# A change to a kernel

A Trainium2 kernel in raw Bass. Each change is traced through the code before it is run; then its result is given, and at the end why.

## The inputs

From the reference program:

~~~python
kernel_name = 'mk_vit_tower_postln_d1_tok_img256_r4_991035'
~~~

The reference program's inputs, by name, type and shape:

~~~text
x: float32 [16, 3, 128, 128]
L0_tok_conv_w: float32 [64, 3, 16, 16]
L0_tok_conv_b: float32 [64]
L0_tok_ln_w: float32 [64]
L0_tok_ln_b: float32 [64]
L0_tok_qkv_w: float32 [192, 64]
L0_tok_qkv_b: float32 [192]
L0_tok_proj_w: float32 [64, 64]
L0_tok_proj_b: float32 [64]
L0_tok_ff_w1: float32 [256, 64]
L0_tok_ff_b1: float32 [256]
L0_tok_ff_w2: float32 [64, 256]
L0_tok_ff_b2: float32 [64]
L0_attn_Wq: float32 [64, 64]
L0_attn_bq: float32 [64]
L0_attn_Wk: float32 [64, 64]
L0_attn_bk: float32 [64]
L0_attn_Wv: float32 [64, 64]
L0_attn_bv: float32 [64]
L0_attn_beta: float32 [2]
L0_ffn_ln1_w: float32 [64]
L0_ffn_ln2_w: float32 [64]
L0_ffn_wq: float32 [64, 64]
L0_ffn_wk: float32 [32, 64]
L0_ffn_wv: float32 [32, 64]
L0_ffn_wo: float32 [64, 64]
L0_ffn_router_w: float32 [8, 64]
L0_ffn_w1: float32 [8, 170, 64]
L0_ffn_w2: float32 [8, 64, 170]
L0_ffn_w3: float32 [8, 170, 64]
~~~

## The kernel

This version passes the check below. Parts that the changes do not touch are left out, as marked.

~~~python
import math
from contextlib import ExitStack
import concourse.bass as bass
from concourse import mybir
ALU = mybir.AluOpType
ACT = mybir.ActivationFunctionType
AX = mybir.AxisListType.X
F32 = mybir.dt.float32
F32R = mybir.dt.float32r
BF16 = mybir.dt.bfloat16
P = 128
B, C, IMG, PATCH = 16, 3, 128, 16
GRID = IMG // PATCH
N = GRID * GRID
D = 64
HALF = 64
COLS = B * N * D // P
HC = COLS // 2
KCH = C * PATCH * PATCH // P
W8 = B // 2
HEADS, HD = 8, 8
SLOTS = HEADS // 2
FF = 256
FH, FHD, FKV = 4, 16, 2
NE, HID = 8, 170
REST = HID - P
PER_REST = P // REST
RESTS = -(-NE // PER_REST)
CH = RESTS + NE
# ... lines 30 to 34 left out
DOWN_AT = [D * n for n in range(CH + 1)]
# ... lines 36 to 42 left out
PACK_C = dict(aq=P, ak=P, av=P, centring=P, abq=1, abk=1, abv=D, beta=2, cosines=2 * N,
              fq=P, fq_turned=P, fk=P, fk_turned=P, fv=2 * FKV * FHD, fo=P, router=NE, rope_cos=N, rope_sin=N,
# ... lines 45 to 56 left out
def build(nc, x0, x1, pack_a, pack_b, pack_c, pack_d, pack_e, out):
    with ExitStack() as ctx:
        def sb(name, shape, dt=F32):
            return ctx.enter_context(nc.sbuf_tensor(name, shape, dt))
        made = {}
        def sem(name):
            if name not in made:
                made[name] = ctx.enter_context(nc.semaphore(name))
            return made[name]
        idle_bf = sb("idle_bf", [P, 512], BF16)
        PS = ctx.enter_context(nc.psum_tensor("PS", [P, 8, 512], F32))
# ... lines 68 to 73 left out
        down_w = sb("down_w", [P, DOWN_AT[CH]])
        def a(name):
            return A[:, columns(PACK_A, name)]
        def b(name):
            return Bp[:, columns(PACK_B, name)]
        def c(name):
            return Cp[:, columns(PACK_C, name)]
# ... lines 81 to 87 left out
        means = sb("means", [P, DOWN_AT[CH] // D])
# ... lines 89 to 98 left out
        pos_b = sb("pos_b", [P, N])
        proj_bias = sb("proj_bias", [P, 1])
        h0 = sb("h0", [P, COLS])
        hidden = shared_f[:, :].rearrange("q (m s c) -> q m s c", m=2, s=2)
        f1 = sb("f1", [P, COLS])
        h2 = sb("h2", [P, COLS])
        h3 = sb("h3", [P, COLS])
# ... lines 106 to 113 left out
        attended = sb("attended", [P, COLS])
        bias = sb("bias", [P, N])
        q2_bias = sb("q2_bias", [P, 1])
# ... lines 117 to 127 left out
        h4 = sb("h4", [P, COLS])
        h4n = kf
        h4f = h0
# ... lines 131 to 135 left out
        causal_bf = sb("causal_bf", [P, 8 * N], BF16)
        ident_bf = sb("ident_bf", [P, P], BF16)
        attended3 = attended
        h5 = f1
        h45 = attended
        h5n = normed
        parts = sb("parts", [P, W8, 2, N])
        xf = sb("xf", [P, 2, 2, HC], F32R)
# ... lines 144 to 163 left out
        def const(value):
            n = CONSTS.index(value)
            return consts[:, n:n + 1]
# ... lines 167 to 172 stand in the diff
            return t[:, g * HC:(g + 1) * HC]
        def vo_part(h2, p, g):
            return vo[HALF * h2:HALF * h2 + HALF, p, 4 * g:4 * g + 4, :, h2, 0:HD]
        def vo3_part(h2, p, g):
            return vo3[HALF * h2:HALF * h2 + HALF, p, 4 * g:4 * g + 4, :, h2, 0:FHD]
# ... lines 178 to 186 left out
        REST_BANKS = (4, 7)
        HIGH_AFTER = 1
        PARTS_AT = 5
# ... lines 190 to 195 stand in the diff
        @block.sync
        def _(sp):
# ... lines 198 to 204 left out
            sp.dma_start(Cp[:, :], pack_c).then_inc(sem("pack_c_loaded"), 16)
            sp.dma_start(down_w[:, :], pack_e).then_inc(sem("down_w_loaded"), 16)
# ... lines 207 to 213 left out
        def _(pe):
            mm, tp = nc.tensor.matmul, nc.tensor.transpose
            ident = a("ident")
            def stay_awake(n, bank, cols=512):
                for _ in range(n):
                    mm(PS[:, bank, 0:cols], idle_bf[:, 0:P], idle_bf[:, 0:cols], start=True, stop=True)
            def conv_products(g, n):
                pe.wait_ge(sem(f"x_loaded{g}_{n}"), 16)
                piece = x1_sb if g else x0_sb
                for k in range(2):
                    for s in range(2):
                        m = mm(PS[HALF * s:HALF * s + HALF, 4 + g, 0:HC], x0_sb[:, n, PAIR + k * D:PAIR + (k + 1) * D],
# ... lines 226 to 232 stand in the diff
                    t = mm(PS[:, CENTRED_BANKS[g], (u % 2) * P:(u % 2 + 1) * P], emb[:, u * P:(u + 1) * P], a("centring"),
                           start=True, stop=True)
# ... lines 235 to 240 left out
            def ffn_up(name, src, u_banks, g):
                pe.wait_ge(sem(name + "_in"), g + 1)
                for m in range(2):
                    for s in range(2):
                        r = slice(HALF * s, HALF * s + HALF)
                        t = mm(PS[:, u_banks[g] + s, m * HC:(m + 1) * HC], b("ff1")[r, m * P:(m + 1) * P],
                               src[r, g * HC:(g + 1) * HC], start=True, stop=True)
                t.then_inc(sem(name + "_up"), 1)
            def ffn_down(name, g, bank):
                for m in range(2):
                    pe.wait_ge(sem(name + "_gelu"), 2 * g + m + 1)
                    for s in range(2):
                        r = slice(HALF * s, HALF * s + HALF)
                        t = mm(PS[r, bank, 0:HC], b("ff2")[:, m * D:(m + 1) * D],
                               hidden[:, m, s, g * HC:(g + 1) * HC], start=(m == 0), stop=(m == 1))
                t.then_inc(sem(name + "_down"), 1)
            def values(src, w, wide, bank, g):
                for u in (2 * g, 2 * g + 1):
                    at = (u % 2) * 2 * wide
                    t = mm(PS[:, bank, at:at + 2 * wide], src[:, u * P:(u + 1) * P], w, start=True, stop=True)
# ... lines 261 to 267 stand in the diff
                values(f1, b("wv"), D, 4 + g, g).then_inc(sem("v1_mm"), 1)
            def scores1(w):
# ... lines 270 to 280 left out
            def turn1(w):
# ... lines 282 to 284 left out
                if w >= 2:
                    pe.wait_ge(sem("att1_probs"), w - 1)
# ... lines 287 to 289 left out
            def mix1(w):
# ... lines 291 to 293 left out
                pe.wait_ge(sem("att1_probs"), w + 1)
# ... lines 295 to 302 left out
                t.then_inc(sem("att1_mixed"), 1)
            def mixed_to_features(name, bank, g):
                pe.wait_ge(sem(name + "_divided"), g + 1)
                for k in range(2):
                    t = tp(PS[:, bank, k * P:(k + 1) * P], s2[:, (2 * g + k) * P:(2 * g + k + 1) * P], ident)
                t.then_inc(sem(name + "_back"), 1)
            def project1(g):
# ... lines 310 to 316 stand in the diff
            conv_products(0, 1)
            stay_awake(1, 3)
            conv_products(0, 2)
            stay_awake(2, 3, 256)
# ... lines 321 to 327 left out
            ffn_up("ffn1", h0, (0, 2), 0)
            centre_embedding(1)
            mm(PS[:, 2, 0:1], b("proj"), b("bv"), start=True, stop=True).then_inc(sem("proj_bv"), 1)
            ffn_down("ffn1", 0, FFN1_BANKS[0])
            stay_awake(1, 3)
# ... lines 333 to 339 stand in the diff
            ffn_down("ffn1", 1, FFN1_BANKS[1])
            scores1(1)
# ... lines 342 to 346 left out
            turn1(1)
            for w in range(3, W8):
# ... lines 349 to 382 stand in the diff
                        r = slice(HALF * s, HALF * s + HALF)
                        t = mm(PS[r, 4 * g, (w % 4) * N:(w % 4 + 1) * N], q2[r, w * N:(w + 1) * N],
                               k2[r, w * N:(w + 1) * N], start=False, stop=True, skip_group_check=True)
                t.then_inc(sem("att2_scores"), 1)
            def values2(g):
                for u in (2 * g, 2 * g + 1):
                    t = mm(PS[:, 4 * g + 2, (u % 2) * HC:(u % 2 + 1) * HC], h3[:, u * P:(u + 1) * P], values_and_centring,
                           start=True, stop=True)
                t.then_inc(sem("v2_mm"), 1)
            def mix2(g):
                pe.wait_ge(sem("v2_ready"), g + 1)
                pe.wait_ge(sem("att2_probs"), g + 1)
                for u in (2 * g, 2 * g + 1):
                    for s in range(2):
                        for p in range(2):
                            r = slice(HALF * p, HALF * p + HALF)
                            at = ((u % 2) * 2 + s) * (D + 1)
# ... lines 400 to 422 stand in the diff
            turn_h4(1)
            turned_pair(0, ("fq", "fq_turned"))
# ... lines 425 to 431 stand in the diff
                    for s in range(2):
                        rows = slice(HALF * s + 32 * hg, HALF * s + 32 * hg + 32)
                        t = mm(PS[HALF * s:HALF * s + HALF, 4 * g + hg, (w % 4) * P:(w % 4 + 1) * P],
                               q3[rows, w * N:(w + 1) * N], k3_heads[rows, w].rearrange("q h n -> q (h n)"),
                               start=False, stop=True, skip_group_check=True)
# ... lines 437 to 444 left out
            def mix3(i):
# ... lines 446 to 450 left out
                for k in range(2):
                    for s in range(2):
                        for p in range(2):
                            of, w = 2 * k + p, 4 * g + 2 * k + p
                            at = ((2 * k + s) * FKV + ch) * wide
                            t = mm(PS[HALF * p:HALF * p + HALF, 3 + 4 * g, at:at + wide],
                                   probs[:, i % 2, of * P + s * HALF:of * P + (s + 1) * HALF],
# ... lines 458 to 466 stand in the diff
                pe.wait_ge(sem("att3_ready"), g + 1)
                for u in (2 * g, 2 * g + 1):
                    t = mm(PS[:, 4 * g, (u % 2) * P:(u % 2 + 1) * P], attended3[:, u * P:(u + 1) * P], c("fo"),
                           start=False, stop=True, skip_group_check=True)
# ... lines 471 to 565 left out
            pe.wait_ge(sem("masks_made"), 3)
# ... lines 567 to 608 left out
        def _(act):
            f = nc.scalar.activation
            def bring_table(func):
                f(table_use[:, :], const(1.0), func)
# ... lines 613 to 617 left out
            def gelus(name, u_banks, g, between=None):
                act.wait_ge(sem(name + "_up"), g + 1)
                for m in range(2):
                    if m == 1 and between:
                        between()
# ... lines 623 to 635 stand in the diff
            f(std[:, 0:4], sq_sums[:, 0:4], ACT.Sqrt, scale=1.0 / D, bias=const(EPS)).then_inc(sem("ln0_std"), 1)
            bring_table(ACT.Gelu_apprx_tanh)
# ... lines 638 to 644 stand in the diff
                    t = f(q_groups[:, 4 * g:4 * g + 4, h, :], PS[:, QKV_AT[g][0][0], 0:HC].rearrange("q (w n) -> q w n", n=N), ACT.Identity,
                          scale=b("group_mask")[:, h:h + 1], bias=b("bq")[:, h:h + 1])
                t.then_inc(sem("q1_act"), 1)
            def last_slot1(g):
                act.wait_ge(sem("kf_ready"), g + 1)
                f(k_slots[:, 4 * g:4 * g + 4, SLOTS - 1, :], half(kf, g).rearrange("q (w n) -> q w n", n=N), ACT.Copy,
                  scale=b("slot_mask")[:, SLOTS - 1:SLOTS]).then_inc(sem("k1_act"), 1)
# ... lines 652 to 659 left out
            act.wait_ge(sem("vo_set"), 3)
            values1(0)
# ... lines 662 to 669 stand in the diff
                    act.wait_ge(sem("att1_mixed"), w - 1)
                f(probs[:, w % 2, :], PS[:, w % 2, :], ACT.Exp, scale=scale1).then_inc(sem("att1_probs"), 1)
                if w == 0:
                    queries1(1)
                if w == 1:
# ... lines 675 to 686 stand in the diff
                    .then_inc(sem("q2_act"), 1)
            for g in range(2):
# ... lines 689 to 692 left out
            for g in range(2):
                act.wait_ge(sem("ln1_in"), g + 1)
                f(half(squares, g), half(sum2, g), ACT.Square).then_inc(sem("ln1_squared"), 1)
                at = slice(4 * g, 4 * g + 4)
                act.wait_ge(sem("ln1_sq_sum"), g + 1)
                f(std_rms[:, at], sq_sums[:, at], ACT.Sqrt, scale=(1.0 + EPS_RMS) / D, bias=const(EPS_RMS * EPS))\
# ... lines 699 to 705 stand in the diff
                act.wait_ge(sem("kr_ready"), g + 1)
                for h in range(2):
                    t = f(k3_heads[:, 4 * g:4 * g + 4, h, :], half(kr, g).rearrange("q (w n) -> q w n", n=N),
                          ACT.Copy, scale=c("fhead_mask")[:, h:h + 1])
# ... lines 710 to 719 left out
            def probabilities3(i):
# ... lines 721 to 723 left out
                f(probs[:, i % 2, :], PS[:, 2 + 4 * (i % 2), :], ACT.Exp, scale=scale3).then_inc(sem("att3_probs"), 1)
# ... lines 725 to 751 left out
            for n in range(2 * CH):
# ... lines 753 to 767 left out
                if n == ROUTE_TURN - 1:
                    act.wait_ge(sem("routes_turned"), 1)
                    f(route_rows[:, :], PS[:, ROUTED_BANK, :], ACT.Copy).then_inc(sem("route_rows_made"), 1)
            for e in range(NE):
# ... lines 772 to 774 left out
                f(spread_w[:, e % 4, :], PS[:, SPREAD_BANKS[e], :], ACT.Copy).then_inc(sem("routes_out"), 1)
            for g in range(2):
# ... lines 777 to 779 left out
                f(half(squares, g), half(h6, g), ACT.Square).then_inc(sem("lnf_squared"), 1)
            roots("lnf", std, 1.0 / D, EPS)
            rows = out.rearrange("(s u p) n d -> s (p n) u d", s=2, p=2)
            for g in range(2):
                act.wait_ge(sem("out_normed"), g + 1)
                act.dma_start(rows[1][:, 2 * g:2 * g + 2], tiles(out_sb).rearrange("q (u s) d -> q u s d", s=2)[:, 2 * g:2 * g + 2, 1])\
                    .then_inc(sem("stored"), 16)
# ... lines 787 to 796 stand in the diff
            for h2_ in range(2):
                pool.wait_ge(sem("vo_set"), h2_ + 1)
                g_.memset(vo[HALF * h2_:HALF * h2_ + HALF, :, :, :, h2_, HD:HD + 1], 1.0).then_inc(sem("vo_set"), 1)
            pool.wait_ge(sem("vo_set"), 3)
            g_.memset(vo3[:, :, :, :, :, :], 0.0).then_inc(sem("vo_set"), 1)
            for h2_ in range(2):
                pool.wait_ge(sem("vo_set"), h2_ + 4)
                g_.memset(vo3[HALF * h2_:HALF * h2_ + HALF, :, :, :, h2_, FHD:FHD + 1], 1.0).then_inc(sem("vo_set"), 1)
            pool.wait_ge(sem("vo_set"), 6)
            pool.wait_ge(sem("ln0_sq_sum"), 2)
            g_.tensor_scalar(std[:, 4:8], sq_sums[:, 4:8], 1.0 / D, EPS, ALU.mult, ALU.add).then_inc(sem("variance"), 1)
            pool.wait_ge(sem("variance"), 1)
            g_.tensor_tensor(rstd[:, 4:8], std[:, 4:8], minus_half[:, 4:8], ALU.pow).then_inc(sem("ln0_rstd"), 1)
            pool.wait_ge(sem("pack_a_loaded"), 16)
            pool.wait_ge(sem("pack_c_loaded"), 16)
            g_.tensor_scalar(router_s[:, :], c("router"), a("ln2"), None, ALU.mult).then_inc(sem("router_made"), 1)
            pool.wait_ge(sem("router_made"), 1)
            g_.tensor_copy(router_parts[:, 0], router_s[:, :]).then_inc(sem("router_made"), 1)
            pool.wait_ge(sem("router_made"), 2)
            g_.tensor_tensor(router_parts[:, 1], router_s[:, :], router_parts[:, 0].bitcast(F32),
                             ALU.subtract).then_inc(sem("router_made"), 1)
# ... lines 818 to 823 stand in the diff
            g_.tensor_tensor(rstd[:, :], std[:, :], minus_half[:, :], ALU.pow).then_inc(sem("ln1_rstd"), 2)
# ... lines 825 to 830 stand in the diff
                g_.tensor_scalar(std_rms[:, at], sq_sums[:, at], EPS_RMS, None, ALU.add).then_inc(sem("variance"), 1)
                pool.wait_ge(sem("variance"), 3 + g)
                g_.tensor_tensor(rstd_rms[:, at], std_rms[:, at], minus_half[:, at], ALU.pow).then_inc(sem("rms2_rstd"), 1)
            g_.tensor_copy(pick_rest[:, :, :].rearrange("k t (n j) -> k (t n) j", n=PER_REST),
                           c("pick_rest").unsqueeze(2).to_broadcast([P, 2 * RESTS * PER_REST, REST]))
            g_.tensor_copy(pick[:, :, :].rearrange("k e (s d) -> k e s d", d=D),
                           c("pick").rearrange("k (e s) -> k e s", s=2).unsqueeze(3).to_broadcast([P, NE, 2, D]))\
                .then_inc(sem("masks_made"), 1)
            def pair(dst, x0, x1, op):
# ... lines 840 to 844 left out
            pair("shift", "logits", spread("top"), ALU.subtract).then_inc(sem("logits_read"), 1)
            pool.wait_ge(routed, 3)
            pair("below1", "rank1", spread("first_rank"), ALU.subtract).then_inc(helped, 1)
            pool.wait_ge(sem("router_silu"), 2)
            pool.wait_ge(routed, 4)
            pair("minus_exp", "silu_minus", small["over_plus"][:, :, :], ALU.mult).then_inc(helped, 1)
# ... lines 851 to 857 left out
            pair("weights", "chosen", spread("rtotal"), ALU.mult).then_inc(helped, 1)
# ... lines 859 to 861 left out
            g_.tensor_copy(route_parts[:, :, :, 0, :].bitcast(F32R), four).then_inc(helped, 1)
            pool.wait_ge(helped, 7)
            g_.tensor_tensor(route_parts[:, :, :, 1, :], four, route_parts[:, :, :, 0, :], ALU.subtract).then_inc(sem("route_split"), 1)
            def sum_pair(dst, other):
                g_.tensor_tensor(product[:, dst], product[:, dst], product[:, other], ALU.add).then_inc(sem("pairs_summed"), 1)
# ... lines 867 to 874 left out
            sum_pair(0, 4)
        @block.vector
# ... lines 877 to 886 stand in the diff
                block_sums(name, w, n)
                return less_means(name, w, n)
            def sum_squares(name, g):
                ve.wait_ge(sem(name + "_squared"), g + 1)
                v.reduce_sum(sq_sums[:, 4 * g:4 * g + 4], tiles(squares)[:, 4 * g:4 * g + 4], AX)\
                    .then_inc(sem(name + "_sq_sum"), 1)
            def invert(name, g, dst, src):
                ts = slice(4 * g, 4 * g + 4)
                ve.wait_ge(sem(name + "_std"), g + 1)
                v.reciprocal(dst[:, ts], src[:, ts]).then_inc(sem(name + "_rstd"), 1)
            def scale(name, g, dst, src, by):
                ts = slice(4 * g, 4 * g + 4)
# ... lines 899 to 901 left out
            def normalised0(g):
                ts = slice(4 * g, 4 * g + 4)
                ve.wait_ge(sem("ln0_rstd"), g + 1)
                v.tensor_tensor(tiles(normed)[:, ts], PS[:, CENTRED_BANKS[g], 0:HC].rearrange("q (t d) -> q t d", d=D),
                                rstd[:, ts].unsqueeze(2).to_broadcast([P, 4, D]), ALU.mult).then_inc(sem("ln0_normed"), 1)
            def place0(g):
                ve.wait_ge(sem("emb_turned"), g + 1)
                v.scalar_tensor_tensor(out=half(h0, g).rearrange("q (w n) -> q w n", n=N),
                                       in0=PS[:, 4 + g, 0:HC].rearrange("q (w n) -> q w n", n=N), scalar=a("ln_w"),
                                       in1=pos_b[:, :].unsqueeze(1).to_broadcast([P, W8 // 2, N]),
                                       op0=ALU.mult, op1=ALU.add).then_inc(sem("ffn1_in"), 1)
            def centre_values2():
# ... lines 914 to 926 stand in the diff
                if g == 1:
                    ve.wait_ge(sem("v1_mm"), 2)
                v.tensor_scalar(half(kf, g), PS[:, bank, at:at + HC], b("bk"), None, ALU.add).then_inc(sem("kf_ready"), 1)
# ... lines 930 to 941 left out
            def shift(name, rows, n):
# ... lines 943 to 946 left out
                v.reduce_max(tops, rows, AX).then_inc(sem(name + "_top"), 1)
# ... lines 948 to 951 left out
            def divide(name, bank, g, heads, size):
                ve.wait_ge(sem(name + "_mixed"), (4 if name == "att1" else 2) * (g + 1))
                mix = PS[:, bank, 0:4 * heads * (size + 1)].rearrange("q (w h d) -> q w h d", w=4, h=heads)
                rec = r1[:, 4 * g:4 * g + 4, 0:heads]
                v.reciprocal(rec, mix[:, :, :, size]).then_inc(sem(name + "_recip"), 1)
                ve.wait_ge(sem(name + "_recip"), g + 1)
                v.tensor_tensor(on[:, 4 * g:4 * g + 4, :].rearrange("q w (h d) -> q w h d", h=heads), mix[:, :, :, 0:size],
# ... lines 959 to 976 stand in the diff
            first_slots1(0, range(3))
            for w in range(W8):
                bank = SCORE_BANKS[w % 2]
                shift("att1", PS[:, bank:bank + 2, 0:HC].rearrange("q b (h n) -> q b h n", n=N), w)
# ... lines 981 to 983 left out
                if w == 2:
                    keys1(1)
# ... lines 986 to 1020 stand in the diff
                ve.wait_ge(sem("att2_scores"), g + 1)
                v.reduce_max(s2_top[:, ts], rows, AX).then_inc(sem("att2_top"), 1)
                ve.wait_ge(sem("att2_top"), g + 1)
                v.tensor_tensor(tiles(s2_shift)[:, ts], rows, s2_top[:, ts].unsqueeze(2).to_broadcast([P, 4, N]),
                                ALU.subtract).then_inc(sem("att2_shifted"), 1)
            for g in range(2):
                ve.wait_ge(sem("v2_mm"), g + 1)
                v.tensor_tensor(v2[:, 4 * g:4 * g + 4, 0:D].rearrange("q (u s) d -> q u s d", s=2),
                                two_products(g, 0).rearrange("q u (s d) -> q u s d", s=2),
                                c("abv").unsqueeze(1).unsqueeze(1).to_broadcast([P, 2, 2, D]), ALU.add).then_inc(sem("v2_ready"), 1)
            def divide2(g):
                ts = slice(4 * g, 4 * g + 4)
                mixed2 = PS[:, 4 * g + 3, 0:4 * (D + 1)].rearrange("q (t d) -> q t d", d=D + 1)
                ve.wait_ge(sem("att2_mixed"), g + 1)
                v.reciprocal(r2[:, ts], mixed2[:, :, D]).then_inc(sem("att2_recip"), 1)
                ve.wait_ge(sem("att2_recip"), g + 1)
                v.tensor_tensor(tiles(o2)[:, ts], mixed2[:, :, 0:D], r2[:, ts].unsqueeze(2).to_broadcast([P, 4, D]),
                                ALU.mult).then_inc(sem("o2_ready"), 1)
            def residual2(g):
                ve.wait_ge(sem("o2_ready"), g + 1)
                v.tensor_tensor(half(sum2, g).rearrange("q (u c) -> q u c", u=2), two_products(g, 1),
                                half(o2, g).rearrange("q (u c) -> q u c", u=2), ALU.add).then_inc(sem("ln1_in"), 1)
            def normalised1(g):
                invert("rms1", g, rstd_rms, std_rms)
                scale("rms1", g, h4n, sum2, rstd_rms).then_inc(sem("h4n_ready"), 1)
# ... lines 1046 to 1053 left out
            cos = c("rope_cos").unsqueeze(1).to_broadcast([P, 4, N])
            sin = c("rope_sin").unsqueeze(1).to_broadcast([P, 4, N])
            for g in range(2):
                cols = slice(g * HC, (g + 1) * HC)
# ... lines 1058 to 1064 stand in the diff
                        t.then_inc(sem("rope_k"), 1)
                        ve.wait_ge(sem("rope_k"), g + 1)
                        v.tensor_tensor(half(kr, g), rope[:, 0, cols], rope[:, 1, cols], ALU.add).then_inc(sem("kr_ready"), 1)
                t.then_inc(sem("rope_q"), 1)
            def shift3(i):
                g, hg = i // 2, i % 2
                shift("att3", PS[:, 4 * g + hg, :].rearrange("q (b h n) -> q b h n", b=2, n=N), i)
            def normalised(g):
                ts = slice(4 * g, 4 * g + 4)
                ve.wait_ge(sem("rms2_rstd"), g + 1)
                v.tensor_tensor(tiles(h5n)[:, ts], PS[:, 4 * g, 0:HC].rearrange("q (t d) -> q t d", d=D),
                                rstd_rms[:, ts].unsqueeze(2).to_broadcast([P, 4, D]), ALU.mult).then_inc(sem("rms2_normed"), 1)
            def low_part(g):
                ts = slice(4 * g, 4 * g + 4)
# ... lines 1079 to 1081 left out
            def turned_copy(g):
                ve.wait_ge(sem("parts_turned"), g + 1)
                v.tensor_copy(xf[:, g, 0, :], PS[:, TURNED_BANKS[0][g], 0:HC]).then_inc(sem("xf_ready0"), 1)
            def residual(g):
                v.tensor_tensor(half(h45, g), PS[:, 4 * g, 0:HC], half(h4, g), ALU.add).then_inc(sem("h45_ready"), 1)
# ... lines 1087 to 1098 stand in the diff
            turned_copy(0)
            sum_squares("rms2", 1)
            residual(0)
# ... lines 1102 to 1112 left out
            for n in range(2 * CH):
# ... lines 1114 to 1116 left out
                v.tensor_tensor(hh[:, ch, :, g * HC:(g + 1) * HC], PS[:, UP_BANKS[n % UPBUF][1], :].rearrange("q (s c) -> q s c", s=2),
                                gate[:, n % UPBUF, :].rearrange("q (s c) -> q s c", s=2), ALU.mult).then_inc(sem("hh_ready"), 1)
# ... lines 1119 to 1148 left out
                if n == ROUTE_AT + 7:
                    ve.wait_ge(helped, 3)
                    v.scalar_tensor_tensor(out=small["rank2"][:, :, :], in0=small["more"][:, :, :], scalar=0.0, in1=rank,
                                           op0=ALU.is_equal, op1=ALU.mult).then_inc(routed, 1)
# ... lines 1153 to 1156 left out
                if n == ROUTE_AT + 9:
                    ve.wait_ge(helped, 5)
                    v.scalar_tensor_tensor(out=small["chosen"][:, :, :], in0=small["below"][:, :, :], scalar=0.0,
                                           in1=small["minus_exp"][:, :, :], op0=ALU.is_equal, op1=ALU.mult).then_inc(routed, 1)
                    ve.wait_ge(routed, 10)
                    sum_of("total", "chosen").then_inc(routed, 1)
                if n == ROUTE_AT + 10:
                    ve.wait_ge(routed, 11)
                    v.scalar_tensor_tensor(out=few["total_eps"][:, :], in0=few["sum"][:, :], scalar=1e-9, in1=few["total"][:, :],
                                           op0=ALU.mult, op1=ALU.add).then_inc(routed, 1)
                    ve.wait_ge(routed, 12)
                    v.reciprocal(few["rtotal"][:, :], few["total_eps"][:, :]).then_inc(routed, 1)
# ... lines 1169 to 1181 stand in the diff
                v.tensor_tensor(hh[0:used, t // 2, t % 2, :], PS[0:used, REST_SPREAD_BANKS[t], :], hh[0:used, t // 2, t % 2, :], ALU.mult)\
                    .then_inc(sem("rest_weighted"), 1)
            for t in range(4):
                weight_rest(t)
            for e in range(NE):
# ... lines 1187 to 1193 left out
                if e == 5:
                    ve.wait_ge(sem("expert_weighted"), 6)
                    v.tensor_tensor(product[:, 4], product[:, 4], product[:, 5], ALU.add).then_inc(sem("experts_summed"), 1)
            ve.wait_ge(sem("expert_weighted"), NE)
            v.tensor_tensor(summed[:, :], product[:, 6], product[:, 7], ALU.add).then_inc(sem("experts_summed"), 1)
            ve.wait_ge(sem("experts_summed"), 2)
            ve.wait_ge(sem("pairs_summed"), 4)
            v.tensor_tensor(summed[:, :], summed[:, :], product[:, 0], ALU.add).then_inc(sem("experts_summed"), 1)
            ve.wait_ge(sem("experts_summed"), 3)
            def total_of(g):
                ve.wait_ge(sem("rest_mm"), g + 1)
                v.tensor_tensor(half(total, g), half(PS[:, REST_BANKS[g], :], g), half(summed, g), ALU.add)\
# ... lines 1206 to 1212 stand in the diff
            residual_of(0)
            residual_of(1)
            for g in range(2):
                sum_squares("lnf", g)
            for g in range(2):
                invert("lnf", g, rstd, std)
                ts = slice(4 * g, 4 * g + 4)
                ve.wait_ge(sem("lnf_rstd"), g + 1)
                v.tensor_tensor(tiles(out_sb)[:, ts], tiles(h6)[:, ts],
                                rstd[:, ts].unsqueeze(2).to_broadcast([P, 4, D]), ALU.mult).then_inc(sem("out_normed"), 1)
def layouts(np, t):
# ... lines 1224 to 1241 left out
    pos = np.arange(N, dtype=np.float32)[:, None]
# ... lines 1243 to 1247 left out
    pack_a = pack(PACK_A, dict(
        ident=np.eye(P, dtype=np.float32), conv_b=col(w("L0_tok_conv_b")),
# ... lines 1250 to 1264 left out
    cosines = np.concatenate([np.cos(two_pi * dist / np.float32(period)) for period in (24.0, 720.0)], axis=1)
# ... lines 1266 to 1275 left out
    pack_c = pack(PACK_C, dict(
        aq=diag(w("L0_attn_Wq").T), ak=diag(w("L0_attn_Wk").T), av=diag(w("L0_attn_Wv").T),
        centring=np.kron(np.eye(2), np.eye(D) - 1.0 / D).astype(np.float32),
        abq=col(w("L0_attn_bq")), abk=col(w("L0_attn_bk")), abv=row(w("L0_attn_bv")), beta=row(w("L0_attn_beta")),
        cosines=both(cosines.astype(np.float32)),
        fq=diag(wq.reshape(D, D).T), fq_turned=diag(wq[:, turned].reshape(D, D).T),
# ... lines 1282 to 1291 left out
    down = np.zeros((P, DOWN_AT[CH]), np.float32)
# ... lines 1293 to 1316 left out
~~~

## The check

Each version is built for the chip and then run in the instruction-level simulator with its race detector on. The run must end, and the outputs must be finite and agree with the reference within bounds. A version can fail by a data race, a semaphore race, a deadlock, NaN or inf, wrong values, a read of memory that it has not written, or a refusal by the build. The simulator fills memory that was never written with NaN and refuses most reads of bytes that still belong to an earlier tile.

## Change 1, to the kernel above

~~~diff
--- before.py
+++ after.py
@@ -167,6 +167,8 @@
         values_and_centring = Cp[:, columns(PACK_C, "av").start:columns(PACK_C, "centring").stop]
         def two_products(g, k):
             return PS[:, 4 * g + 2, :].rearrange("q (u k c) -> q u k c", u=2, k=2)[:, :, k]
+        ident_r = sb("ident_r", [P, P], F32R)
+        bias_parts = sb("bias_parts", [P, 2, N], F32R)
         def tiles(t):
             return t[:, :].rearrange("q (t d) -> q t d", d=D)
         def half(t, g):
@@ -190,6 +192,7 @@
         ROUTE_AT = 6
         ROUTE_TURN = 2 * CH - 2
         CENTRED_BANKS = (6, 7)
+        TURNED_PAIR_BANKS = ((2, 6), (4, 5))
         QKV_AT = (((0, 0), (1, 0), (4, 0)), ((1, 0), (5, HC), (5, 0)))
         FFN1_BANKS = (6, 1)
         block = ctx.enter_context(nc.Block())
@@ -226,7 +229,7 @@
                                piece[:, n, (2 * k + s) * HC:(2 * k + s + 1) * HC],
                                start=(n == 0 and k == 0), stop=(n == KCH // 2 - 1 and k == 1))
                 if n == KCH // 2 - 1:
-                    m.then_inc(sem(f"conv_summed{g}"), 1)
+                    m.then_inc(sem("conv_summed"), 1)
             def centre_embedding(g):
                 pe.wait_ge(sem(f"emb_ready{g}"), 1)
                 for u in (2 * g, 2 * g + 1):
@@ -261,7 +264,7 @@
                 return t
             def queries_keys1(g):
                 (q_bank, q_at), (k_bank, k_at), _ = QKV_AT[g]
-                pe.wait_ge(sem(f"f1_ready{g}"), 1)
+                pe.wait_ge(sem("f1_ready"), g + 1)
                 mm(PS[:, q_bank, q_at:q_at + HC], b("wq"), half(f1, g), start=True, stop=True).then_inc(sem("q1_mm"), 1)
                 mm(PS[:, k_bank, k_at:k_at + HC], b("wk"), half(f1, g), start=True, stop=True).then_inc(sem("k1_mm"), 1)
             def values1(g):
@@ -310,7 +313,7 @@
                 pe.wait_ge(sem("att1_ready"), g + 1)
                 mm(PS[:, 2 + g, 0:HC], b("proj"), half(attended, g),
                    start=True, stop=True).then_inc(sem("proj_mm"), 1)
-            pe.wait_ge(sem("idle_made"), 1)
+            pe.wait_ge(sem("set_up"), 1)
             stay_awake(7, 3)
             conv_products(0, 0)
             stay_awake(1, 3)
@@ -333,7 +336,7 @@
             queries_keys1(0)
             turn_embedding(1)
             values1(0)
-            pe.wait_ge(sem("proj_bias_made"), 1)
+            pe.wait_ge(sem("biases_made"), 2)
             ffn_up("ffn1", h0, (0, 2), 1)
             pe.wait_ge(sem("vo_set"), 3)
             scores1(0)
@@ -349,34 +352,31 @@
                 scores1(w)
                 turn1(w - 1)
                 mix1(w - 2)
+            mixed_to_features("att1", 0, 0)
             turn1(W8 - 1)
             mix1(W8 - 2)
-            mixed_to_features("att1", 0, 0)
             mix1(W8 - 1)
             project1(0)
+            stay_awake(1, 7)
             mixed_to_features("att1", 1, 1)
-            stay_awake(1, 7)
+            ffn_up("ffn2", h2, (4, 2), 0)
             project1(1)
-            ffn_up("ffn2", h2, (4, 0), 0)
-            ffn_up("ffn2", h2, (4, 0), 1)
-            for g in range(2):
-                ffn_down("ffn2", g, 6 + g)
+            ffn_down("ffn2", 0, 6)
+            ffn_up("ffn2", h2, (4, 2), 1)
+            def queries_keys2(g):
+                pe.wait_ge(sem("h3_ready"), g + 1)
+                mm(PS[:, 4 * g, 0:HC], c("aq"), half(h3, g), start=True, stop=True).then_inc(sem("q2_mm"), 1)
+                mm(PS[:, 4 * g + 1, 0:HC], c("ak"), half(h3, g), start=True, stop=True).then_inc(sem("k2_mm"), 1)
             def turn2(g):
                 pe.wait_ge(sem("att2_shifted"), g + 1)
                 for u in (2 * g, 2 * g + 1):
                     t = tp(PS[:, 4 * g + 1, (u % 2) * P:(u % 2 + 1) * P], s2_shift[:, u * P:(u + 1) * P], ident)
                 t.then_inc(sem("att2_turned"), 1)
-            pe.wait_ge(sem("pack_c_loaded"), 16)
-            for g in range(2):
-                pe.wait_ge(sem("h3_ready"), g + 1)
-                cols = slice(g * HC, (g + 1) * HC)
-                mm(PS[:, 4 * g, 0:HC], c("aq"), h3[:, cols], start=True, stop=True).then_inc(sem("q2_mm"), 1)
-                mm(PS[:, 4 * g + 1, 0:HC], c("ak"), h3[:, cols], start=True, stop=True).then_inc(sem("k2_mm"), 1)
-            pe.wait_ge(sem("bias_made"), 2)
-            for g in range(2):
+            def scores2(g):
                 pe.wait_ge(sem("q2_act"), g + 1)
-                mm(PS[:, 4 * g, 0:HC].rearrange("q (w n) -> q w n", n=N), ident, bias[:, :].unsqueeze(1).to_broadcast([P, 4, N]),
-                   start=True, stop=True, skip_group_check=True)
+                for n in range(2):
+                    mm(PS[:, 4 * g, 0:HC].rearrange("q (w n) -> q w n", n=N), ident_r[:, :],
+                       bias_parts[:, n].unsqueeze(1).to_broadcast([P, 4, N]), start=(n == 0), stop=(n == 1), skip_group_check=True)
                 pe.wait_ge(sem("k2_dve"), g + 1)
                 for w in range(4 * g, 4 * g + 4):
                     for s in range(2):
@@ -400,23 +400,35 @@
                             t = mm(PS[r, 4 * g + 3, at:at + D + 1], p2[r, u, s * HALF:(s + 1) * HALF],
                                    v2[r, 2 * u + s, :], start=True, stop=True)
                 t.then_inc(sem("att2_mixed"), 1)
-            turn2(0)
+            def open_scores3(i):
+                mm(PS[:, 4 * (i // 2) + i % 2, :], ident_bf[:, :], causal_bf[:, :], start=True, stop=True, skip_group_check=True)
+            pe.wait_ge(sem("pack_c_loaded"), 16)
+            queries_keys2(0)
+            ffn_down("ffn2", 1, 7)
+            pe.wait_ge(sem("bias_step"), 4)
+            scores2(0)
+            queries_keys2(1)
             pe.wait_ge(sem("v2_centred"), 2)
             values2(0)
+            scores2(1)
+            turn2(0)
+            values2(1)
             turn2(1)
-            values2(1)
             mix2(0)
             mix2(1)
-            stay_awake(6, 1)
+            pe.wait_ge(sem("masks_made"), 2)
+            open_scores3(0)
+            open_scores3(1)
+            stay_awake(4, 5)
             def turn_h4(g):
                 pe.wait_ge(sem("h4n_ready"), g + 1)
                 for u in (2 * g, 2 * g + 1):
-                    t = tp(PS[:, 4 * g, (u % 2) * P:(u % 2 + 1) * P], h4n[:, u * P:(u + 1) * P], ident)
+                    t = tp(PS[:, 3 + 4 * g, (u % 2) * P:(u % 2 + 1) * P], h4n[:, u * P:(u + 1) * P], ident)
                 t.then_inc(sem("h4_turned"), 1)
             def turned_pair(g, pair):
                 pe.wait_ge(sem("h4f_ready"), g + 1)
                 for n, name in enumerate(pair):
-                    t = mm(PS[:, 1 + 4 * g + (pair[0] == "fq"), n * HC:(n + 1) * HC], c(name), half(h4f, g), start=True, stop=True)
+                    t = mm(PS[:, TURNED_PAIR_BANKS[g][pair[0] == "fq"], n * HC:(n + 1) * HC], c(name), half(h4f, g), start=True, stop=True)
                 t.then_inc(sem("qk3_mm"), 1)
             turn_h4(0)
             turned_pair(0, ("fk", "fk_turned"))
@@ -425,7 +437,8 @@
             turned_pair(1, ("fk", "fk_turned"))
             turned_pair(1, ("fq", "fq_turned"))
             def scores3(g, hg):
-                mm(PS[:, 4 * g + hg, :], ident_bf[:, :], causal_bf[:, :], start=True, stop=True, skip_group_check=True)
+                if g == 1:
+                    open_scores3(2 + hg)
                 pe.wait_ge(sem("q3_ready"), g + 1)
                 pe.wait_ge(sem("k3_ready"), g + 1)
                 for w in range(4 * g, 4 * g + 4):
@@ -458,9 +471,9 @@
                                    vo3[:, p, (w // 2) * 2 + s, ch].rearrange("q e d -> q (e d)"), start=True, stop=True)
                 t.then_inc(sem("att3_mixed"), 1)
             def open3(g):
-                pe.wait_ge(sem("h4_ready"), g + 1)
-                mm(PS[:, 4 * g, 0:HC], ident, half(h4, g), start=True, stop=True, skip_group_check=True)
-            pe.wait_ge(sem("masks_made"), 2)
+                pe.wait_ge(sem("h4_split"), 2 * (g + 1))
+                for n in range(2):
+                    mm(PS[:, 4 * g, 0:HC], ident_r[:, :], xf[:, g, n], start=(n == 0), stop=(n == 1), skip_group_check=True)
             def values3(g):
                 values(h4f, c("fv"), FKV * FHD, 3 + 4 * g, g).then_inc(sem("v3_mm"), 1)
             def output3(g):
@@ -623,13 +636,13 @@
                     f(hidden[:, m, :, g * HC:(g + 1) * HC],
                       PS[:, u_banks[g]:u_banks[g] + 2, m * HC:(m + 1) * HC],
                       ACT.Gelu_apprx_tanh, bias=b("ff1_b")[:, m:m + 1]).then_inc(sem(name + "_gelu"), 1)
-            act.wait_ge(sem("consts_made"), 1)
+            act.wait_ge(sem("set_up"), 2)
             bring_table(ACT.Sqrt)
             def squares0(g):
                 act.wait_ge(sem("emb_centred"), g + 1)
                 f(half(squares, g), PS[:, CENTRED_BANKS[g], 0:HC], ACT.Square).then_inc(sem("ln0_squared"), 1)
             act.wait_ge(sem("pack_a_loaded"), 16)
-            act.wait_ge(sem("conv_summed0"), 1)
+            act.wait_ge(sem("conv_summed"), 1)
             f(half(emb, 0), PS[:, 4, 0:HC], ACT.Identity, bias=a("conv_b")).then_inc(sem("emb_ready0"), 1)
             squares0(0)
             act.wait_ge(sem("ln0_sq_sum"), 1)
@@ -638,7 +651,7 @@
             act.wait_ge(sem("pack_b_loaded"), 16)
             gelus("ffn1", (0, 2), 0, lambda: squares0(1))
             act.wait_ge(sem("ffn1_down"), 1)
-            f(half(f1, 0), PS[:, FFN1_BANKS[0], 0:HC], ACT.Identity, bias=b("ff2_b")).then_inc(sem("f1_ready0"), 1)
+            f(half(f1, 0), PS[:, FFN1_BANKS[0], 0:HC], ACT.Identity, bias=b("ff2_b")).then_inc(sem("f1_ready"), 1)
             def queries1(g):
                 act.wait_ge(sem("q1_mm"), g + 1)
                 for h in range(2):
@@ -662,8 +675,11 @@
             gelus("ffn1", (0, 2), 1)
             bring_table(ACT.Exp)
             act.wait_ge(sem("ffn1_down"), 2)
-            f(half(f1, 1), PS[:, FFN1_BANKS[1], 0:HC], ACT.Identity, bias=b("ff2_b")).then_inc(sem("f1_ready1"), 1)
+            f(half(f1, 1), PS[:, FFN1_BANKS[1], 0:HC], ACT.Identity, bias=b("ff2_b")).then_inc(sem("f1_ready"), 1)
             scale1 = float(HD) ** -0.5
+            def attended_copy1(g):
+                act.wait_ge(sem("att1_back"), g + 1)
+                f(half(attended, g), PS[:, g, 0:HC], ACT.Copy).then_inc(sem("att1_ready"), 1)
             for w in range(W8):
                 act.wait_ge(sem("att1_turned"), w + 1)
                 if w >= 2:
@@ -675,12 +691,13 @@
                     last_slot1(1)
                 if w == 2:
                     values1(1)
-            for g in range(2):
-                act.wait_ge(sem("att1_back"), g + 1)
-                f(half(attended, g), PS[:, g, 0:HC], ACT.Copy).then_inc(sem("att1_ready"), 1)
-            for g in range(2):
-                gelus("ffn2", (4, 0), g)
-            act.wait_ge(sem("bias_made"), 2)
+                if w == W8 - 2:
+                    attended_copy1(0)
+            bring_table(ACT.Gelu_apprx_tanh)
+            attended_copy1(1)
+            for g in range(2):
+                gelus("ffn2", (4, 2), g)
+            act.wait_ge(sem("q2_bias_made"), 1)
             for g in range(2):
                 act.wait_ge(sem("q2_mm"), g + 1)
                 f(half(q2, g), PS[:, 4 * g, 0:HC], ACT.Identity, scale=float(D) ** -0.5, bias=q2_bias[:, :])\
@@ -699,7 +716,7 @@
                     .then_inc(sem("rms1_std"), 1)
             for g in range(2):
                 act.wait_ge(sem("h4_turned"), g + 1)
-                f(half(h4f, g), PS[:, 4 * g, 0:HC], ACT.Copy, scale=c("ln1")).then_inc(sem("h4f_ready"), 1)
+                f(half(h4f, g), PS[:, 3 + 4 * g, 0:HC], ACT.Copy, scale=c("ln1")).then_inc(sem("h4f_ready"), 1)
                 if g == 0:
                     bring_table(ACT.Exp)
             for g in range(2):
@@ -787,10 +804,10 @@
         @block.gpsimd
         def _(pool):
             g_ = nc.gpsimd
-            g_.memset(idle_bf[:, :], 0.0).then_inc(sem("idle_made"), 1)
+            g_.memset(idle_bf[:, :], 0.0).then_inc(sem("set_up"), 1)
             for n, value in enumerate(CONSTS):
                 t = g_.memset(consts[:, n:n + 1], value)
-            t.then_inc(sem("consts_made"), 1)
+            t.then_inc(sem("set_up"), 1)
             g_.memset(minus_half[:, :], -0.5)
             g_.memset(v2[:, :, D:D + 1], 1.0)
             g_.memset(vo[:, :, :, :, :, :], 0.0).then_inc(sem("vo_set"), 1)
@@ -818,6 +835,18 @@
             g_.tensor_copy(causal_bf[:, :].rearrange("q (t n) -> q t n", t=4),
                            c("causal").unsqueeze(1).to_broadcast([P, 4, 2 * N])).then_inc(sem("masks_made"), 1)
             g_.tensor_copy(ident_bf[:, :], a("ident")).then_inc(sem("masks_made"), 1)
+            g_.tensor_copy(ident_r[:, :], a("ident"))
+            g_.tensor_scalar(q2_bias[:, :], c("abq"), float(D) ** -0.5, None, ALU.mult).then_inc(sem("q2_bias_made"), 1)
+            for k in range(2):
+                cosines = c("cosines")[:, k * N:(k + 1) * N]
+                t = g_.tensor_scalar(cosines, cosines, c("beta")[:, k:k + 1], None, ALU.mult)
+            t.then_inc(sem("bias_step"), 1)
+            pool.wait_ge(sem("bias_step"), 1)
+            g_.tensor_tensor(bias[:, :], c("cosines")[:, 0:N], c("cosines")[:, N:2 * N], ALU.add).then_inc(sem("bias_step"), 1)
+            pool.wait_ge(sem("bias_step"), 2)
+            g_.tensor_copy(bias_parts[:, 0], bias[:, :]).then_inc(sem("bias_step"), 1)
+            pool.wait_ge(sem("bias_step"), 3)
+            g_.tensor_tensor(bias_parts[:, 1], bias[:, :], bias_parts[:, 0].bitcast(F32), ALU.subtract).then_inc(sem("bias_step"), 1)
             pool.wait_ge(sem("ln1_sq_sum"), 2)
             g_.tensor_scalar(std[:, :], sq_sums[:, :], 1.0 / D, EPS, ALU.mult, ALU.add).then_inc(sem("variance"), 1)
             pool.wait_ge(sem("variance"), 2)
@@ -825,6 +854,11 @@
             for g in range(2):
                 pool.wait_ge(sem("rope_q"), g + 1)
                 g_.tensor_tensor(half(q3, g), half(rope[:, 2], g), half(rope[:, 3], g), ALU.add).then_inc(sem("q3_ready"), 1)
+            for g in range(2):
+                pool.wait_ge(sem("h4_ready"), g + 1)
+                g_.tensor_copy(xf[:, g, 0], half(h4, g)).then_inc(sem("h4_split"), 1)
+                pool.wait_ge(sem("h4_split"), 2 * g + 1)
+                g_.tensor_tensor(xf[:, g, 1], half(h4, g), xf[:, g, 0].bitcast(F32), ALU.subtract).then_inc(sem("h4_split"), 1)
             for g in range(2):
                 at = slice(4 * g, 4 * g + 4)
                 pool.wait_ge(sem("rms2_sq_sum"), g + 1)
@@ -877,10 +911,10 @@
         def _(ve):
             v = nc.vector
             def block_sums(name, w, n):
-                v.reduce_sum(means[:, 0:n], w.rearrange("q (n d) -> q n d", d=D), AX).then_inc(sem(name + "_sum"), 1)
+                v.reduce_sum(means[:, 0:n], w.rearrange("q (n d) -> q n d", d=D), AX).then_inc(sem("block_sums"), 1)
             def less_means(name, w, n):
                 blocks = w.rearrange("q (n d) -> q n d", d=D)
-                ve.wait_ge(sem(name + "_sum"), 1)
+                ve.wait_ge(sem("block_sums"), 1 + ("av", "abv", "down").index(name))
                 return v.scalar_tensor_tensor(out=blocks, in0=means[:, 0:n].unsqueeze(2).to_broadcast([P, n, D]),
                                               scalar=-1.0 / D, in1=blocks, op0=ALU.mult, op1=ALU.add)
             def centre(name, w, n):
@@ -914,13 +948,6 @@
                 centre("av", c("av"), 2).then_inc(sem("v2_centred"), 1)
                 ve.wait_ge(sem("v2_centred"), 1)
                 centre("abv", c("abv"), 1).then_inc(sem("v2_centred"), 1)
-            def make_bias():
-                v.tensor_scalar(q2_bias[:, :], c("abq"), float(D) ** -0.5, None, ALU.mult)
-                v.tensor_scalar(bias[:, :], c("cosines")[:, N:2 * N], c("beta")[:, 1:2], None, ALU.mult)\
-                    .then_inc(sem("bias_made"), 1)
-                ve.wait_ge(sem("bias_made"), 1)
-                v.scalar_tensor_tensor(out=bias[:, :], in0=c("cosines")[:, 0:N], scalar=c("beta")[:, 0:1], in1=bias[:, :],
-                                       op0=ALU.mult, op1=ALU.add).then_inc(sem("bias_made"), 1)
             def keys1(g):
                 ve.wait_ge(sem("k1_mm"), g + 1)
                 bank, at = QKV_AT[g][1]
@@ -959,18 +986,18 @@
                                 rec.unsqueeze(3).to_broadcast([P, 4, heads, size]), ALU.mult)\
                     .then_inc(sem(name + "_divided"), 1)
             ve.wait_ge(sem("pack_a_loaded"), 16)
-            v.tensor_scalar(pos_b[:, :], a("pos"), a("ln_b"), None, ALU.add).then_inc(sem("pos_b_made"), 1)
+            v.tensor_scalar(pos_b[:, :], a("pos"), a("ln_b"), None, ALU.add).then_inc(sem("biases_made"), 1)
             sum_squares("ln0", 0)
             invert("ln0", 0, rstd, std)
             normalised0(0)
-            ve.wait_ge(sem("pos_b_made"), 1)
+            ve.wait_ge(sem("biases_made"), 1)
             place0(0)
-            ve.wait_ge(sem("conv_summed1"), 1)
+            ve.wait_ge(sem("conv_summed"), 2)
             v.tensor_scalar(half(emb, 1), PS[:, 5, 0:HC], a("conv_b"), None, ALU.add).then_inc(sem("emb_ready1"), 1)
             sum_squares("ln0", 1)
             ve.wait_ge(sem("pack_b_loaded"), 16)
             ve.wait_ge(sem("proj_bv"), 1)
-            v.tensor_tensor(proj_bias[:, :], PS[:, 2, 0:1], b("bp"), ALU.add).then_inc(sem("proj_bias_made"), 1)
+            v.tensor_tensor(proj_bias[:, :], PS[:, 2, 0:1], b("bp"), ALU.add).then_inc(sem("biases_made"), 1)
             normalised0(1)
             keys1(0)
             place0(1)
@@ -986,35 +1013,38 @@
                     first_slots1(1, range(3))
                 if w == 3:
                     values1(1)
-                if w == 4:
-                    ve.wait_ge(sem("pack_c_loaded"), 16)
-                    centre_values2()
-                if w == 5:
-                    make_bias()
                 if w == 6:
                     divide("att1", 4, 0, HEADS, HD)
             ve.wait_ge(sem("up_w_loaded"), 16)
             v.tensor_scalar(up_hi[:, :], up_w[:, :], a("ln2"), None, ALU.mult).then_inc(sem("up_high"), 1)
+            ve.wait_ge(sem("pack_c_loaded"), 16)
+            centre_values2()
             divide("att1", 5, 1, HEADS, HD)
-            ve.wait_ge(sem("proj_bias_made"), 1)
+            ve.wait_ge(sem("biases_made"), 2)
             ve.wait_ge(sem("up_high"), 1)
-            for g in range(2):
+            def residual1(g):
                 ve.wait_ge(sem("proj_mm"), g + 1)
                 v.scalar_tensor_tensor(out=half(h2, g), in0=PS[:, 2 + g, 0:HC], scalar=proj_bias[:, 0:1],
                                        in1=half(h0, g), op0=ALU.add, op1=ALU.add).then_inc(sem("ffn2_in"), 1)
+            def up_low(g):
                 up = slice(g * CH * P, (g + 1) * CH * P)
                 v.scalar_tensor_tensor(out=up_lo[:, up], in0=up_w[:, up], scalar=a("ln2"), in1=up_hi[:, up].bitcast(F32),
                                        op0=ALU.mult, op1=ALU.subtract).then_inc(sem("up_split"), 1)
-            ve.wait_ge(sem("v2_centred"), 2)
-            ve.wait_ge(sem("down_w_loaded"), 16)
-            block_sums("down", down_w[:, :], DOWN_AT[CH] // D)
-            for g in range(2):
+            def ffn2_out(g):
                 ve.wait_ge(sem("ffn2_down"), g + 1)
                 v.scalar_tensor_tensor(out=half(h3, g), in0=PS[:, 6 + g, 0:HC], scalar=b("ff2_b"),
                                        in1=half(h2, g), op0=ALU.add, op1=ALU.add).then_inc(sem("h3_ready"), 1)
-            for g in range(2):
+            def keys2(g):
                 ve.wait_ge(sem("k2_mm"), g + 1)
                 v.tensor_scalar(half(k2, g), PS[:, 4 * g + 1, 0:HC], c("abk"), None, ALU.add).then_inc(sem("k2_dve"), 1)
+            residual1(0)
+            up_low(0)
+            residual1(1)
+            ffn2_out(0)
+            up_low(1)
+            keys2(0)
+            ffn2_out(1)
+            keys2(1)
             for g in range(2):
                 ts = slice(4 * g, 4 * g + 4)
                 rows = PS[:, 4 * g, 0:HC].rearrange("q (w n) -> q w n", n=N)
@@ -1058,7 +1088,7 @@
                 for n in range(4):
                     ve.wait_ge(sem("qk3_mm"), 2 * g + n // 2 + 1)
                     t = v.tensor_tensor(rope[:, n, cols].rearrange("q (w n) -> q w n", n=N),
-                                        PS[:, 1 + 4 * g + n // 2, (n % 2) * HC:(n % 2 + 1) * HC].rearrange(
+                                        PS[:, TURNED_PAIR_BANKS[g][n // 2], (n % 2) * HC:(n % 2 + 1) * HC].rearrange(
                                             "q (w n) -> q w n", n=N),
                                         sin if n % 2 else cos, ALU.mult)
                     if n == 1:
@@ -1087,12 +1117,15 @@
             shift3(0)
             shift3(1)
             scale("ln1", 0, h4, sum2, rstd).then_inc(sem("h4_ready"), 1)
+            ve.wait_ge(sem("v2_centred"), 2)
+            ve.wait_ge(sem("down_w_loaded"), 16)
+            block_sums("down", down_w[:, :], DOWN_AT[CH] // D)
             shift3(2)
+            divide("att3", 3, 0, FH, FHD)
             scale("ln1", 1, h4, sum2, rstd).then_inc(sem("h4_ready"), 1)
-            divide("att3", 3, 0, FH, FHD)
             shift3(3)
+            sum_squares("rms2", 0)
             less_means("down", down_w[:, :], DOWN_AT[CH] // D).then_inc(sem("down_centred"), 1)
-            sum_squares("rms2", 0)
             normalised(0)
             divide("att3", 7, 1, FH, FHD)
             low_part(0)
@@ -1169,13 +1202,13 @@
                 if n in (ROUTE_AT + 11, ROUTE_AT + 12):
                     g = n - ROUTE_AT - 11
                     ts = slice(4 * g, 4 * g + 4)
-                    v.reduce_sum(means[:, ts], tiles(h45)[:, ts], AX).then_inc(sem("h45_sum"), 1)
+                    v.reduce_sum(means[:, ts], tiles(h45)[:, ts], AX).then_inc(sem("h45_step"), 1)
                 if n in (ROUTE_AT + 13, ROUTE_AT + 14):
                     g = n - ROUTE_AT - 13
                     ts = slice(4 * g, 4 * g + 4)
-                    ve.wait_ge(sem("h45_sum"), g + 1)
+                    ve.wait_ge(sem("h45_step"), g + 1)
                     v.scalar_tensor_tensor(out=tiles(h45)[:, ts], in0=means[:, ts].unsqueeze(2).to_broadcast([P, 4, D]),
-                                           scalar=-1.0 / D, in1=tiles(h45)[:, ts], op0=ALU.mult, op1=ALU.add).then_inc(sem("h45_centred"), 1)
+                                           scalar=-1.0 / D, in1=tiles(h45)[:, ts], op0=ALU.mult, op1=ALU.add).then_inc(sem("h45_step"), 1)
             def weight_rest(t):
                 used = REST * len(experts_of(t // 2))
                 ve.wait_ge(sem("rests_spread"), t + 1)
@@ -1206,7 +1239,7 @@
                     .then_inc(sem("total_ready"), 1)
             def residual_of(g):
                 ve.wait_ge(sem("total_turned"), g + 1)
-                ve.wait_ge(sem("h45_centred"), g + 1)
+                ve.wait_ge(sem("h45_step"), g + 3)
                 v.tensor_tensor(half(h6, g), PS[:, FINAL_BANKS[g], 0:HC], half(h45, g), ALU.add).then_inc(sem("h6_ready"), 1)
             total_of(0)
             total_of(1)
~~~

### Trace

1. Hunks in order.
- Setup: `ident_r`, `bias_parts` (F32R, 512 B per partition each); `TURNED_PAIR_BANKS = ((2, 6), (4, 5))`.
- Semaphore merges: `conv_summed`, `f1_ready`, `set_up`, `biases_made`, `block_sums`, `h45_step`.
- PE, attention 1 tail: `mixed_to_features("att1", 0, 0)` moves before `turn1(W8 - 1)`; `stay_awake(1, 7)` moves; ffn2 up banks become (4, 2) and are interleaved.
- PE, attention 2: `queries_keys2`, `scores2` with a two-part F32R bias; `values2` reordered; masks wait moves up; `open_scores3(0)` and `(1)` write banks 0 and 1; `stay_awake(4, 5)`.
- PE, attention 3: `turn_h4` to banks 3 and 7; turned pairs to 2, 6, 4, 5; `open3` reads `xf`.
- ACT: `attended_copy1(0)` inside the loop at w = 6; gelu table load; `q2_bias_made`; h4f read from banks 3 and 7.
- Pool: `ident_r`, `q2_bias`, cosines scaled in place, `bias_step` 1 to 4, the h4 split with `h4_split` 1 to 4.
- DVE: `make_bias` removed, `centre_values2` moved, residual and ffn2 steps interleaved, rope banks, block sums for `down` moved, the divide for att3 moved.

2. Merged counters. `set_up` is incremented twice by Pool: 1 after `idle_bf`, 2 after the last constant. PE waits 1, ACT waits 2. `conv_summed` is PE only, and the skill's TensorE page says matmuls complete in program order. `f1_ready` is ACT only and `biases_made` DVE only, with waits 1 and 2 in the order of their increments. `block_sums` goes av = 1, abv = 2, down = 3, matching `1 + index`. `h45_step`: n = 17 and 18 give 1 and 2; n = 19 waits 1 and gives 3; n = 20 waits 2 and gives 4; `residual_of` waits 3 and 4. No count is off.

3. Attention 1 tail on PE. The loop `for w in range(3, W8)` runs `scores1(w)`, `turn1(w - 1)`, `mix1(w - 2)`. First trip, w = 3: turn1(2), mix1(1). Middle trip, w = 5: turn1(4), mix1(3), so `att1_mixed` reaches 4. Last trip, w = 7: scores1(7), turn1(6), mix1(5). The next call is now `mixed_to_features("att1", 0, 0)`, which writes `PS[:, 0, 0:P]` and `PS[:, 0, P:2 * P]`, bank 0, columns 0 to 255.

4. Who else owns bank 0 at that point? ACT runs `f(probs[:, w % 2, :], PS[:, w % 2, :], ACT.Exp, scale=scale1)` after `att1_turned` reaches w + 1. For w = 6 it reads all 512 columns of bank 0, which hold the output of turn1(6). The body of `turn1` is partly left out, but its printed guard, `if w >= 2: pe.wait_ge(sem("att1_probs"), w - 1)`, fits banks alternating by w % 2: turn1(6) waits for probs 5, that is, exp(4) finished with bank 0.

5. Does anything make PE see exp(6) finish before the transposes? The PE waits so far are: turn1(6) waits `att1_probs` 5; mix1(5) waits `att1_probs` w + 1 = 6, which is exp(5) on bank 1. `mixed_to_features` itself waits only `att1_divided` 1. Exp(6) is the seventh increment. The old order had `mix1(W8 - 2)`, that is mix1(6), before this call, with its wait for `att1_probs` 7; that wait now comes after the write.

6. Could `att1_divided` carry the order? DVE runs `divide("att1", 4, 0, HEADS, HD)` at w == 6. It waits `att1_mixed` 4 and then its own `att1_recip` 1. `att1_mixed` 4 comes from mix1(3), which knows of `att1_probs` 4. DVE's shift(6) precedes turn1(6), so it cannot have waited for exp(6). Lines 981 to 983 are left out, but they sit ahead of the w == 6 divide, after shift(6); shift(6) is already two stages before exp(6), and none of the printed lines there waits `att1_probs` 7.

7. Could ACT's side close it? `attended_copy1(0)` follows exp(6) on ACT and waits `att1_back` 1. That orders the copy after the transposes, and says nothing about the transposes waiting for exp(6). Exp(6) needs `att1_turned` 7 and `att1_mixed` 5. With turn1(6) done, ACT starts reading bank 0 while PE only has mix1(5) left, whose inputs were ready one round earlier. The two are free to overlap: a PE write and an ACT read of the same bytes in one bank. The skill's PSUM page states that such a pair raises a collision and returns wrong reads. This is an unordered access pair.

8. `turn1(W8 - 1)` writes bank 1 after waiting `att1_probs` 6; `mixed_to_features("att1", 1, 1)` comes after mix1(7), which waits probs 8. That half is ordered; only g = 0 moved ahead of its guard.

9. Bias path. Pool's scaled cosines give `bias_step` 1, the sum 2, the high part 3, the low part 4, with waits 1, 2, 3 between. PE waits 4, and `ident_r` precedes these on Pool. Both operands of each bias matmul are F32R. The low part reads `bias_parts[:, 0].bitcast(F32)` after wait 3. The values are sound.

10. Split of h4. Pool writes `xf[:, g, 0]` and then `xf[:, g, 1]`, counts 1, 2 and 3, 4; `open3` waits 2 and 4. `turned_copy(g)` overwrites `xf` after `parts_turned`, whose data descends from `open3(g)`. Bank 4g was read by shift3 before `h4_ready`, and `h4_split` inherits that order.

11. New banks. `turned_pair(0, ("fq", ...))` writes bank 6, read by `residual2(1)`. `h4f_ready` 1 comes from ACT after its loop waited `ln1_in` 2, so that read is done. `open_scores3(0)` and `(1)` follow `att2_shifted` 1 and `att2_probs` 1, which free banks 0 and 1. `turn_h4` in banks 3 and 7 follows `divide2` through the data.

12. `open_scores3(2)` writes bank 4 before `scores3(1, 0)` waits `q3_ready` 2, while rope for g = 1 now reads bank 4. Whether an earlier wait, such as one on a shifted score, comes first depends on a call order that is left out. This stays open and is possible only.

13. Weighing. The merges, the F32R bias and the split hold. The first fault met is bank 0: PE's transposes of `mixed_to_features("att1", 0, 0)` against ACT's exp for w = 6, with no semaphore path in the printed lines. Bank 4 in step 12 is a second possible race of the same kind. Wrong values could follow from the first, but the race detector would report the unordered pair. The forecast is a data race.

Verdict before the run: it fails with a data race (chance of passing: 6 in 100).

### Result

The version failed with a data race.

~~~text
PsumBankConflict: PSUM bank conflict (core 0): Activation READ(PS) and the earlier PE WRITE(PS) both use PSUM bank 0, partitions 0-31, and nothing orders them: the earlier instruction is PE instruction #163 and engine Activation is only synchronized with PE instructions through #153.
Prior Instruction I-291 :  PE Matmult out=[dt.float32@PS_set+128:[[4096, 128], [1, 128]]] in=[dt.float32@pack_a_sb_set:[[324, 128], [1, 128]], dt.float32@s2_set+128:[[512, 128], [1, 128]]] start_tensor_calc=True stop_tensor_calc=True is_transpose=True tile_size=(128, 128) tile_position=(0, 0)  update:S[att1_back]++1
Current Instruction I-833 : ACT Activation wait:S[att1_mixed]>=5 out=[dt.float32@probs_set:[[1024, 128], [1, 512]]] in=[dt.float32@PS_set:[[4096, 128], [1, 512]], 0, 0.3535533905932738, 0] func=ActivationFunctionType.Exp  update:S[att1_probs]++1
~~~

## Trying a fix

Steps 4 to 7 found it: PE #163 is the bank 0 transpose, and Activation I-833, waiting `att1_mixed` 5, is exp(6). PE lacks `att1_probs` 7 there; a wait supplies it and keeps the hoist. Step 12's bank 4 opening, likely alike, moves behind its function's waits.

~~~diff
--- before.py
+++ after.py
@@ -353,4 +353,5 @@
                 turn1(w - 1)
                 mix1(w - 2)
+            pe.wait_ge(sem("att1_probs"), W8 - 1)
             mixed_to_features("att1", 0, 0)
             turn1(W8 - 1)
@@ -438,8 +439,8 @@
             turned_pair(1, ("fq", "fq_turned"))
             def scores3(g, hg):
+                pe.wait_ge(sem("q3_ready"), g + 1)
+                pe.wait_ge(sem("k3_ready"), g + 1)
                 if g == 1:
                     open_scores3(2 + hg)
-                pe.wait_ge(sem("q3_ready"), g + 1)
-                pe.wait_ge(sem("k3_ready"), g + 1)
                 for w in range(4 * g, 4 * g + 4):
                     for s in range(2):
~~~

Exp(6) needs only turn1(6) and mix1(4), both issued before the new wait, so PE cannot deadlock on it; the eighth `att1_probs` increment follows turn1(7), after the wait. For bank 4, `q3_ready` 2 follows all rope reads, and the same two waits already stood in that function. No count or space changes. The remaining risk is a later bank or operand race that this first fault hid, especially around left-out lines. Chance of passing: 83 in 100.

The patched version passed the check.

The run confirms that the patched version is ordered in the simulator; it was not run on a chip. The bank 0 wait cures the reported fault and keeps the hoist, but PE can no longer start those transposes during exp(6). The `scores3` hunk is a guess at left-out calls that no run tested alone, so its need is unproven; it gives up opening bank 4 before that function's waits.

## Why change 1 failed

The rule comes from the message and the Trainium skill's PSUM page: a PE write and a ScalarE read of one bank and quadrant must not overlap. By that page an overlap on a chip raises a collision error and mostly gives the reader wrong data. In the kernel before, `mix1(W8 - 2)` stood ahead of the transposes, and its `att1_probs` wait protected bank 0. Not run on a chip.

The trace in hindsight. The forecast was right, by the real cause. Step 5 decided it, and steps 6 and 7 closed the other paths.

Step 4 rests partly on the omitted body of `turn1`, and step 2's `conv_summed` order partly on omitted calls.

The failing run settles bank 0 only. Step 12's bank 4 doubt, rope's reads against `open_scores3(2)`, was not reached by it. The patched version does not have it: `q3_ready` 2, now waited first, follows `rope_q` 2. Whether an omitted wait already covered it is not shown.

To carry over. When a call that writes PSUM is moved ahead of others on its engine, list the semaphore waits inside the calls it overtakes. Then check that a wait still ahead of it, directly or through another engine, covers the last access by any other engine to that bank and quadrant.
